# A change to a kernel

A Trainium2 kernel in raw Bass. Each change is traced through the code before it is run; then its result is given, and at the end why.

## The inputs

The reference program's inputs, by name, type and shape:

~~~text
x: float32 [32, 64, 1024]
cond_128: float32 [32, 128]
L0_cond_W0: float32 [128, 128]
L0_cond_b0: float32 [128]
L0_cond_W1: float32 [128, 128]
L0_cond_b1: float32 [128]
L0_cond_W2: float32 [128, 8]
L0_cond_b2: float32 [8]
L0_cond_weight: float32 [8, 64, 64, 1]
L0_cond_bias_k: float32 [8, 64]
L0_ffn_W_base: float32 [1024, 1024]
L0_ffn_gate_W: float32 [8, 1024]
L0_ffn_A: float32 [8, 8, 1024]
L0_ffn_B: float32 [8, 1024, 8]
~~~

## The kernel

This version passes the check below.

~~~python
import concourse.bass as bass
from concourse import mybir
from contextlib import ExitStack
F32 = mybir.dt.float32
F32R = mybir.dt.float32r
U32 = mybir.dt.uint32
I32 = mybir.dt.int32
ACT = mybir.ActivationFunctionType
ALU = mybir.AluOpType
AX = mybir.AxisListType
P = 128
BATCH, CH, D = 32, 64, 1024
TOK = BATCH * CH
TILES = TOK // P
PAIRS = TILES // 2
KC = D // P
K = 8
E, R = 8, 8
ER = E * R
SCALING = 2.0
HID = 128
GZ = E + ER
OG = P // K
NG = CH // OG
G = 3
WIDTH = [364, 366, 366]
FIRST = [0, 364, 730]
NCOL = GZ + D
assert sum(WIDTH) == NCOL
SKIP = [GZ, 0, 0]
OUT0 = [0, WIDTH[0] - GZ, WIDTH[0] - GZ + WIDTH[1]]
OUTN = [WIDTH[0] - GZ, WIDTH[1], WIDTH[2]]
C_EMB, C_W0, C_W1, C_W2 = 0, 32, 160, 288
C_B0, C_B1, C_B2 = 296, 297, 298
C_MLP = 306
C_BK = 306
C_WL = C_BK + P
C_ALL = C_WL + NG * P
PC = 2
PIECES = G * KC // PC
PER_G = KC // PC
def build(nc, x, xt, wext, bt, small, out):
    x_t = x.rearrange("b c h -> (b c) h").rearrange("(t p) h -> t p h", p=P)
    out_t = out.rearrange("b c h -> (b c) h").rearrange("(t p) h -> t p h", p=P)
    with ExitStack() as ctx:
        def sb(name, shape, dt=F32):
            return ctx.enter_context(nc.sbuf_tensor(name, shape, dt))
        def ps(name):
            return ctx.enter_context(nc.psum_tensor(name, [P, 512], F32))
        def sem(name):
            return ctx.enter_context(nc.semaphore(name))
        w_raw = sb("w_raw", [P, KC * NCOL])
        w_hi = sb("w_hi", [P, KC * NCOL], F32R)
        w_lo = sb("w_lo", [P, KC * NCOL], F32R)
        fold = sb("fold", [P, PC * max(WIDTH)])
        w_part = sb("w_part", [P, NCOL])
        w_sum = sb("w_sum", [P, NCOL])
        b_hi = sb("b_hi", [P, D], F32R)
        b_lo = sb("b_lo", [P, D], F32R)
        xt_raw = sb("xt_raw", [P, 2, D])
        xt_hi = sb("xt_hi", [P, 2, D], F32R)
        xt_lo = sb("xt_lo", [P, 2, D], F32R)
        x_nat = sb("x_nat", [P, 2, D])
        z_hi = sb("z_hi", [P, NCOL], F32R)
        z_lo = sb("z_lo", [P, NCOL], F32R)
        out_sb = sb("out_sb", [P, 2, D])
        agg = sb("agg", [P, TILES, CH])
        blk_hi = sb("blk_hi", [P, 2, P], F32R)
        blk_lo = sb("blk_lo", [P, 2, P], F32R)
        bias = sb("bias", [P, TILES])
        par = sb("par", [P, C_ALL])
        act_g = sb("act_g", [P, 2, BATCH])
        ones = sb("ones", [P, P])
        att_max = sb("att_max", [BATCH, 1])
        att_exp = sb("att_exp", [BATCH, K])
        att_sum = sb("att_sum", [BATCH, 1])
        att_inv = sb("att_inv", [BATCH, 1])
        att_rep = sb("att_rep", [BATCH, OG, K])
        att_t = sb("att_t", [P, BATCH])
        att_diag = sb("att_diag", [P, OG, BATCH])
        ident32 = sb("ident32", [BATCH, BATCH])
        group_mask = sb("group_mask", [P, OG])
        ident = sb("ident", [P, P])
        ident_r = sb("ident_r", [P, P], F32R)
        expert_i = sb("expert_i", [P, E], I32)
        expert_no = sb("expert_no", [P, E])
        logits = sb("logits", [P, E])
        z_a = sb("z_a", [P, ER])
        top = sb("top", [P, 8])
        top_at = sb("top_at", [P, 8], U32)
        onehot = sb("onehot", [P, 2, E])
        ratio = sb("ratio", [P, 1])
        denom = sb("denom", [P, 1])
        weight = sb("weight", [P, 2])
        gate_a = sb("gate_a", [P, E])
        gate = sb("gate", [P, E])
        lora = sb("lora", [P, ER])
        lora_split = sb("lora_split", [P, 2, ER], F32R)
        lora_t = sb("lora_t", [P, P], F32R)
        z_ps = [ps(f"z_ps{g}") for g in range(G)]
        o_ps = [ps(f"o_ps{g}") for g in range(G)]
        t_ps = ps("t_ps")
        s_ps = ps("s_ps")
        mlp_loaded = sem("mlp_loaded")
        par_loaded = sem("par_loaded")
        bt_loaded = sem("bt_loaded")
        xt_loaded = [sem("xt_loaded_even"), sem("xt_loaded_odd")]
        xn_loaded = [sem("xn_loaded_even"), sem("xn_loaded_odd")]
        w_loaded = [sem(f"w_loaded{n}") for n in range(PIECES)]
        out_stored = [sem("out_stored_even"), sem("out_stored_odd")]
        consts = sem("consts")
        zeros_ready = sem("zeros_ready")
        expert_ready = sem("expert_ready")
        ident_ready = sem("ident_ready")
        mlp_mm = sem("mlp_mm")
        mlp_g = sem("mlp_g")
        att_step = sem("att_step")
        att_exped = sem("att_exped")
        att_mm = sem("att_mm")
        diag_ready = sem("diag_ready")
        bias_mm = sem("bias_mm")
        bias_ready = sem("bias_ready")
        agg_mm = sem("agg_mm")
        agg_ready = sem("agg_ready")
        w_hi_ready = sem("w_hi_ready")
        w_lo_ready = sem("w_lo_ready")
        fold_step = sem("fold_step")
        fold_g2 = sem("fold_g2")
        sum_mm = sem("sum_mm")
        sum_ready = sem("sum_ready")
        b_hi_ready = sem("b_hi_ready")
        b_lo_ready = sem("b_lo_ready")
        x_hi_ready = sem("x_hi_ready")
        x_lo_ready = sem("x_lo_ready")
        x_biased = sem("x_biased")
        z_done = sem("z_done")
        z_hi_ready = sem("z_hi_ready")
        z_lo_ready = sem("z_lo_ready")
        blk_hi_ready = sem("blk_hi_ready")
        blk_lo_ready = sem("blk_lo_ready")
        o_done = sem("o_done")
        gate_step = sem("gate_step")
        ratio_ready = sem("ratio_ready")
        lora_t_mm = sem("lora_t_mm")
        lora_t_ready = sem("lora_t_ready")
        main_done = sem("main_done")
        evacuated = sem("evacuated")
        GATE_STEPS = 13
        def w_cols(w, g, k):
            at = KC * FIRST[g] + k * WIDTH[g]
            return w[:, at:at + WIDTH[g]]
        def piece(w, n):
            g, q = n // PER_G, n % PER_G
            at = KC * FIRST[g] + q * PC * WIDTH[g]
            return w[:, at:at + PC * WIDTH[g]]
        def z_cols(z, g):
            return z[:, FIRST[g]:FIRST[g] + WIDTH[g]]
        block = ctx.enter_context(nc.Block())
        @block.sync
        def _(sp):
            def load_xt(t, parity):
                sp.dma_start(xt_raw[:, parity, :], xt[t]).then_inc(xt_loaded[parity], 16)
            def load_xn(t, parity):
                sp.dma_start(x_nat[:, parity, :], x_t[t]).then_inc(xn_loaded[parity], 16)
            sp.dma_start(par[:, 0:C_MLP], small[:, 0:C_MLP]).then_inc(mlp_loaded, 16)
            load_xt(0, 0)
            for n in range(PIECES):
                sp.dma_start(piece(w_raw, n), piece(wext, n)).then_inc(w_loaded[n], 16)
                if n == 1:
                    sp.dma_start(par[:, C_MLP:C_ALL], small[:, C_MLP:C_ALL]).then_inc(par_loaded, 16)
                if n == 7:
                    load_xt(1, 1)
            for half in range(2):
                sp.dma_start(out_sb[half * ER:(half + 1) * ER, 0, :], bt).then_inc(bt_loaded, 16)
            load_xn(0, 0)
            load_xn(1, 1)
            def step(j, parity, load=True):
                t = 2 * j + parity
                if load:
                    sp.wait_ge(x_lo_ready, t)
                    load_xt(t + 1, 1 - parity)
                sp.wait_ge(evacuated, G * t)
                sp.dma_start(out_t[t - 1], out_sb[:, 1 - parity, :]).then_inc(out_stored[1 - parity], 16)
                if load:
                    load_xn(t + 1, 1 - parity)
            step(0, 1)
            with sp.Fori(1, PAIRS - 1) as j:
                step(j, 0)
                step(j, 1)
            step(PAIRS - 1, 0)
            step(PAIRS - 1, 1, load=False)
            for g in range(G):
                sp.wait_ge(evacuated, G * (TILES - 1) + g + 1)
                cols = slice(OUT0[g], OUT0[g] + OUTN[g])
                sp.dma_start(out_t[TILES - 1][:, cols], out_sb[:, 1, cols]).then_inc(out_stored[1], 16)
            sp.wait_ge(out_stored[0], PAIRS * 16)
            sp.wait_ge(out_stored[1], (PAIRS - 1 + G) * 16)
        @block.gpsimd
        def _(pool):
            nc.gpsimd.memset(ones[:, :], 1.0).then_inc(consts, 1)
            nc.gpsimd.memset(ident32[:, :], 0.0).then_inc(consts, 1)
            nc.gpsimd.memset(group_mask[:, :], 1.0).then_inc(consts, 1)
            nc.gpsimd.memset(ident[:, :], 0.0).then_inc(consts, 1)
            nc.gpsimd.memset(blk_hi[:, :, :].bitcast(U32), 0).then_inc(zeros_ready, 1)
            nc.gpsimd.memset(blk_lo[:, :, :].bitcast(U32), 0).then_inc(zeros_ready, 1)
            pool.wait_ge(consts, 4)
            nc.gpsimd.affine_select(out=ident32[:, :], in_=ident32[:, :], compare_op=ALU.not_equal, fill=1.0,
                                    base=0, pattern=[[-1, BATCH]], channel_multiplier=1).then_inc(consts, 1)
            nc.gpsimd.affine_select(out=group_mask[:, :], in_=group_mask[:, :], compare_op=ALU.is_ge, fill=0.0,
                                    base=0, pattern=[[-K, OG]], channel_multiplier=1).then_inc(consts, 1)
            pool.wait_ge(consts, 6)
            nc.gpsimd.affine_select(out=group_mask[:, :], in_=group_mask[:, :], compare_op=ALU.is_ge, fill=0.0,
                                    base=K - 1, pattern=[[K, OG]], channel_multiplier=-1).then_inc(consts, 1)
            nc.gpsimd.affine_select(out=ident[:, :], in_=ident[:, :], compare_op=ALU.not_equal, fill=1.0,
                                    base=0, pattern=[[-1, P]], channel_multiplier=1).then_inc(consts, 1)
            nc.gpsimd.iota(expert_i[:, :], pattern=[[1, E]], base=0, channel_multiplier=0).then_inc(consts, 1)
            pool.wait_ge(consts, 9)
            nc.gpsimd.tensor_copy(expert_no[:, :], expert_i[:, :]).then_inc(expert_ready, 1)
            def x_low(t, parity):
                pool.wait_ge(x_hi_ready, t + 1)
                nc.gpsimd.tensor_tensor(xt_lo[:, parity, :], xt_raw[:, parity, :],
                                        xt_hi[:, parity, :].bitcast(F32), ALU.subtract).then_inc(x_lo_ready, 1)
            def fold_group(g):
                width = PC * WIDTH[g]
                n0 = PER_G * g
                pool.wait_ge(w_loaded[n0], 16)
                for q in range(1, PER_G):
                    pool.wait_ge(w_loaded[n0 + q], 16)
                    if q > 1:
                        pool.wait_ge(fold_step, n0 + q - 1)
                    nc.gpsimd.tensor_tensor(fold[:, 0:width], piece(w_raw, n0) if q == 1 else fold[:, 0:width],
                                            piece(w_raw, n0 + q), ALU.add).then_inc(fold_step, 1)
                pool.wait_ge(fold_step, n0 + PER_G - 1)
                nc.gpsimd.tensor_tensor(z_cols(w_part, g), fold[:, 0:WIDTH[g]], fold[:, WIDTH[g]:width],
                                        ALU.add).then_inc(fold_step, 1)
            def step(j, parity):
                t = 2 * j + parity
                x_low(t + 1, 1 - parity)
            x_low(0, 0)
            fold_group(0)
            x_low(1, 1)
            fold_group(1)
            step(0, 1)
            with pool.Fori(1, PAIRS - 1) as j:
                step(j, 0)
                step(j, 1)
            step(PAIRS - 1, 0)
        @block.scalar
        def _(act):
            def x_high(j, parity, first=False):
                t = 2 * j + parity
                act.wait_ge(xt_loaded[parity], (j + 1) * 16)
                if not first:
                    act.wait_ge(z_done, G * (t - 1))
                nc.scalar.activation(xt_hi[:, parity, :], xt_raw[:, parity, :], ACT.Copy).then_inc(x_hi_ready, 1)
            def w_high(n):
                act.wait_ge(w_loaded[n], 16)
                nc.scalar.activation(piece(w_hi, n), piece(w_raw, n), ACT.Copy).then_inc(w_hi_ready, 1)
            def z_high(t, g, first=False):
                act.wait_ge(z_done, G * t + g + 1)
                if not first:
                    act.wait_ge(o_done, G * (t - 1) + g + 1)
                nc.scalar.activation(z_cols(z_hi, g), z_ps[g][:, 0:WIDTH[g]], ACT.Copy).then_inc(z_hi_ready, 1)
            def block_high(t, parity, first=False):
                if not first:
                    act.wait_ge(o_done, G * (t - 1))
                for s in range(2):
                    rows = slice(CH * s, CH * (s + 1))
                    nc.scalar.activation(blk_hi[rows, parity, rows],
                                         agg[rows, bass.ds(t, 1), :].rearrange("p t c -> p (t c)"),
                                         ACT.Copy).then_inc(blk_hi_ready, 1)
            def sum_copy(g):
                act.wait_ge(sum_mm, g + 1)
                nc.scalar.activation(z_cols(w_sum, g), s_ps[:, 0:WIDTH[g]], ACT.Copy).then_inc(sum_ready, 1)
            def step(j, parity, last=False):
                t = 2 * j + parity
                z_high(t - 1, 2)
                act.wait_ge(lora_t_mm, t)
                nc.scalar.activation(lora_t[:, :], t_ps[:, 0:P], ACT.Copy).then_inc(lora_t_ready, 1)
                if not last:
                    x_high(j + parity, 1 - parity)
                z_high(t, 0)
                block_high(t, parity)
                z_high(t, 1)
                ratio_exp(t)
            def ratio_exp(t):
                act.wait_ge(gate_step, GATE_STEPS * t + 3)
                nc.scalar.activation(ratio[:, 0:1], top[:, 0:1], ACT.Exp, bias=top[:, 1:2],
                                     scale=-1.0).then_inc(ratio_ready, 1)
            nc.scalar.preload_act_table(ACT.Gelu)
            act.wait_ge(mlp_loaded, 16)
            for layer, at in ((0, C_B0), (1, C_B1)):
                act.wait_ge(mlp_mm, layer + 1)
                nc.scalar.activation(act_g[:, layer, :], s_ps[:, BATCH * layer:BATCH * (layer + 1)], ACT.Gelu,
                                     bias=par[:, at:at + 1]).then_inc(mlp_g, 1)
            nc.scalar.preload_act_table(ACT.Exp)
            act.wait_ge(att_step, 1)
            nc.scalar.activation(att_exp[:, :], s_ps[0:BATCH, 64:64 + K], ACT.Exp, bias=att_max[:, 0:1],
                                 accum_out=att_sum[:, 0:1]).then_inc(att_exped, 1)
            x_high(0, 0, first=True)
            for n in range(PER_G + 1):
                w_high(n)
            for g in range(NG):
                act.wait_ge(agg_mm, g + 1)
                src = (o_ps + [t_ps])[g][0:CH, :].rearrange("p (o t s) -> p t o s", o=OG, s=2)[:, :, :, 0]
                nc.scalar.activation(agg[0:CH, :, OG * g:OG * (g + 1)], src, ACT.Copy).then_inc(agg_ready, 1)
                w_high(PER_G + 1 + g)
            act.wait_ge(zeros_ready, 2)
            act.wait_ge(agg_ready, 2 * NG)
            block_high(0, 0, first=True)
            z_high(0, 0, first=True)
            sum_copy(0)
            x_high(0, 1, first=True)
            for n in range(2 * PER_G + 1, PIECES):
                w_high(n)
            z_high(0, 1, first=True)
            act.wait_ge(consts, 8)
            nc.scalar.activation(ident_r[:, :], ident[:, :], ACT.Copy).then_inc(ident_ready, 1)
            ratio_exp(0)
            act.wait_ge(bt_loaded, 32)
            nc.scalar.activation(b_hi[:, :], out_sb[:, 0, :], ACT.Copy).then_inc(b_hi_ready, 1)
            z_high(0, 2, first=True)
            act.wait_ge(lora_t_mm, 1)
            nc.scalar.activation(lora_t[:, :], t_ps[:, 0:P], ACT.Copy).then_inc(lora_t_ready, 1)
            sum_copy(1)
            sum_copy(2)
            x_high(1, 0)
            z_high(1, 0)
            block_high(1, 1, first=True)
            z_high(1, 1)
            ratio_exp(1)
            with act.Fori(1, PAIRS - 1) as j:
                step(j, 0)
                step(j, 1)
            step(PAIRS - 1, 0)
            step(PAIRS - 1, 1, last=True)
            z_high(TILES - 1, 2)
            act.wait_ge(lora_t_mm, TILES)
            nc.scalar.activation(lora_t[:, :], t_ps[:, 0:P], ACT.Copy).then_inc(lora_t_ready, 1)
        @block.vector
        def _(dve):
            def w_low(n):
                dve.wait_ge(w_hi_ready, n + 1)
                nc.vector.tensor_tensor(piece(w_lo, n), piece(w_raw, n), piece(w_hi, n).bitcast(F32),
                                        ALU.subtract).then_inc(w_lo_ready, 1)
            def z_low(t, g):
                dve.wait_ge(z_hi_ready, G * t + g + 1)
                nc.vector.tensor_tensor(z_cols(z_lo, g), z_ps[g][:, 0:WIDTH[g]], z_cols(z_hi, g).bitcast(F32),
                                        ALU.subtract).then_inc(z_lo_ready, 1)
            def block_low(t, parity):
                dve.wait_ge(blk_hi_ready, 2 * t + 2)
                for s in range(2):
                    rows = slice(CH * s, CH * (s + 1))
                    nc.vector.tensor_tensor(blk_lo[rows, parity, rows],
                                            agg[rows, bass.ds(t, 1), :].rearrange("p t c -> p (t c)"),
                                            blk_hi[rows, parity, rows].bitcast(F32),
                                            ALU.subtract).then_inc(blk_lo_ready, 1)
            def x_bias(j, parity):
                t = 2 * j + parity
                dve.wait_ge(xn_loaded[parity], (j + 1) * 16)
                nc.vector.scalar_tensor_tensor(x_nat[:, parity, :], w_sum[:, GZ:NCOL], bias[:, bass.ds(t, 1)],
                                               x_nat[:, parity, :], ALU.mult, ALU.add).then_inc(x_biased, 1)
            def gating(t, first=False):
                base = GATE_STEPS * t
                dve.wait_ge(o_done, G * t + 1)
                nc.vector.scalar_tensor_tensor(logits[:, :], w_sum[:, 0:E], bias[:, bass.ds(t, 1)],
                                               o_ps[0][:, 0:E], ALU.mult, ALU.add).then_inc(gate_step, 1)
                dve.wait_ge(gate_step, base + 1)
                nc.vector.scalar_tensor_tensor(z_a[:, :], w_sum[:, E:GZ], bias[:, bass.ds(t, 1)],
                                               o_ps[0][:, E:GZ], ALU.mult, ALU.add).then_inc(gate_step, 1)
                nc.vector.max(top[:, :], logits[:, :]).then_inc(gate_step, 1)
                dve.wait_ge(ratio_ready, t + 1)
                nc.vector.tensor_scalar(denom[:, :], ratio[:, :], 1.0, 1.0 / SCALING,
                                        ALU.add, ALU.mult).then_inc(gate_step, 1)
                nc.vector.max_index(top_at[:, :], top[:, :], logits[:, :]).then_inc(gate_step, 1)
                dve.wait_ge(gate_step, base + 4)
                nc.vector.reciprocal(weight[:, 0:1], denom[:, :]).then_inc(gate_step, 1)
                dve.wait_ge(gate_step, base + 5)
                nc.vector.tensor_tensor(onehot[:, :, :], expert_no[:, None, :].to_broadcast([P, 2, E]),
                                        top_at[:, 0:2, None].to_broadcast([P, 2, E]),
                                        ALU.is_equal).then_inc(gate_step, 1)
                dve.wait_ge(gate_step, base + 6)
                nc.vector.tensor_tensor(weight[:, 1:2], weight[:, 0:1], ratio[:, :],
                                        ALU.mult).then_inc(gate_step, 1)
                dve.wait_ge(gate_step, base + 7)
                nc.vector.tensor_scalar(gate_a[:, :], onehot[:, 0, :], weight[:, 0:1], None,
                                        ALU.mult).then_inc(gate_step, 1)
                dve.wait_ge(gate_step, base + 9)
                nc.vector.scalar_tensor_tensor(gate[:, :], onehot[:, 1, :], weight[:, 1:2], gate_a[:, :],
                                               ALU.mult, ALU.add).then_inc(gate_step, 1)
                dve.wait_ge(gate_step, base + 10)
                nc.vector.tensor_tensor(lora[:, :].rearrange("p (e r) -> p e r", r=R),
                                        z_a[:, :].rearrange("p (e r) -> p e r", r=R),
                                        gate[:, :, None].to_broadcast([P, E, R]),
                                        ALU.mult).then_inc(gate_step, 1)
                dve.wait_ge(gate_step, base + 11)
                nc.vector.tensor_copy(lora_split[:, 0, :], lora[:, :]).then_inc(gate_step, 1)
                dve.wait_ge(gate_step, base + 12)
                nc.vector.tensor_tensor(lora_split[:, 1, :], lora[:, :], lora_split[:, 0, :].bitcast(F32),
                                        ALU.subtract).then_inc(gate_step, 1)
            def add_out(j, parity, first=False):
                t = 2 * j + parity
                dve.wait_ge(x_biased, t + 1)
                if not first:
                    dve.wait_ge(out_stored[parity], j * 16)
                for g in range(G):
                    cols = slice(OUT0[g], OUT0[g] + OUTN[g])
                    dve.wait_ge(main_done, G * t + g + 1)
                    nc.vector.tensor_tensor(out_sb[:, parity, cols], o_ps[g][:, SKIP[g]:SKIP[g] + OUTN[g]],
                                            x_nat[:, parity, cols], ALU.add).then_inc(evacuated, 1)
            def step(j, parity, early=False):
                t = 2 * j + parity
                z_low(t - 1, 2)
                x_bias(j, parity)
                z_low(t, 0)
                add_out(j - 1 + parity, 1 - parity, first=early)
                block_low(t, parity)
                z_low(t, 1)
                gating(t)
            dve.wait_ge(mlp_mm, 3)
            nc.vector.tensor_reduce(att_max[:, 0:1], s_ps[0:BATCH, 64:64 + K], AX.X, ALU.max,
                                    negate=True).then_inc(att_step, 1)
            dve.wait_ge(att_exped, 1)
            nc.vector.reciprocal(att_inv[:, :], att_sum[:, :]).then_inc(att_step, 1)
            dve.wait_ge(att_step, 2)
            nc.vector.tensor_scalar(att_rep[:, :, :], att_exp[:, None, :].to_broadcast([BATCH, OG, K]),
                                    att_inv[:, 0:1], None, ALU.mult).then_inc(att_step, 1)
            dve.wait_ge(att_mm, 1)
            nc.vector.tensor_copy(att_t[:, :], s_ps[:, 96:96 + BATCH]).then_inc(att_step, 1)
            dve.wait_ge(att_step, 4)
            dve.wait_ge(consts, 7)
            nc.vector.tensor_tensor(att_diag[:, :, :], group_mask[:, :, None].to_broadcast([P, OG, BATCH]),
                                    att_t[:, None, :].to_broadcast([P, OG, BATCH]),
                                    ALU.mult).then_inc(diag_ready, 1)
            for n in range(PER_G):
                w_low(n)
            dve.wait_ge(bias_mm, 1)
            for s in range(2):
                rows = slice(CH * s, CH * (s + 1))
                src = s_ps[rows, 128:128 + BATCH].rearrange("p (t s) -> p t s", s=2)[:, :, s]
                nc.vector.tensor_copy(bias[rows, :], src).then_inc(bias_ready, 1)
            for g in range(NG):
                dve.wait_ge(agg_mm, g + 1)
                src = (o_ps + [t_ps])[g][CH:P, :].rearrange("p (o t s) -> p t o s", o=OG, s=2)[:, :, :, 1]
                nc.vector.tensor_copy(agg[CH:P, :, OG * g:OG * (g + 1)], src).then_inc(agg_ready, 1)
                w_low(PER_G + g)
            block_low(0, 0)
            z_low(0, 0)
            for n in range(2 * PER_G, PIECES):
                w_low(n)
            z_low(0, 1)
            dve.wait_ge(expert_ready, 1)
            dve.wait_ge(bias_ready, 2)
            dve.wait_ge(sum_ready, 1)
            gating(0)
            g = G - 1
            nc.vector.tensor_reduce(z_cols(w_part, g),
                                    w_raw[:, KC * FIRST[g]:KC * NCOL].rearrange("p (k n) -> p n k", k=KC),
                                    AX.X, ALU.add).then_inc(fold_g2, 1)
            dve.wait_ge(b_hi_ready, 1)
            nc.vector.tensor_tensor(b_lo[:, :], out_sb[:, 0, :], b_hi[:, :].bitcast(F32),
                                    ALU.subtract).then_inc(b_lo_ready, 1)
            z_low(0, 2)
            dve.wait_ge(sum_ready, G)
            x_bias(0, 0)
            z_low(1, 0)
            add_out(0, 0, first=True)
            x_bias(0, 1)
            block_low(1, 1)
            z_low(1, 1)
            gating(1)
            step(1, 0, early=True)
            step(1, 1)
            with dve.Fori(2, PAIRS) as j:
                step(j, 0)
                step(j, 1)
            z_low(TILES - 1, 2)
            add_out(PAIRS - 1, 1)
        @block.tensor
        def _(pe):
            def z_group(t, parity, g, chunks=range(KC), by_piece=False, first=False):
                if not first:
                    pe.wait_ge(z_lo_ready, G * (t - 1) + g + 1)
                for k in chunks:
                    if by_piece and k % PC == 0:
                        pe.wait_ge(w_hi_ready, PER_G * g + k // PC + 1)
                        pe.wait_ge(w_lo_ready, PER_G * g + k // PC + 1)
                    hi = xt_hi[:, parity, k * P:(k + 1) * P]
                    lo = xt_lo[:, parity, k * P:(k + 1) * P]
                    dst = z_ps[g][:, 0:WIDTH[g]]
                    nc.tensor.matmul(dst, hi, w_cols(w_hi, g, k), start=(k == 0), stop=False)
                    nc.tensor.matmul(dst, hi, w_cols(w_lo, g, k), start=False, stop=False)
                    last = nc.tensor.matmul(dst, lo, w_cols(w_hi, g, k), start=False, stop=(k == KC - 1))
                if k == KC - 1:
                    last.then_inc(z_done, 1)
            def o_group(t, parity, g, first=False):
                pe.wait_ge(z_lo_ready, G * t + g + 1)
                if g == 0:
                    pe.wait_ge(blk_lo_ready, 2 * (t + 1))
                if not first:
                    pe.wait_ge(evacuated, G * (t - 1) + g + 1)
                dst = o_ps[g][:, 0:WIDTH[g]]
                nc.tensor.matmul(dst, blk_hi[:, parity, :], z_cols(z_hi, g), start=True, stop=False,
                                 skip_group_check=True)
                nc.tensor.matmul(dst, blk_hi[:, parity, :], z_cols(z_lo, g), start=False, stop=False,
                                 skip_group_check=True)
                nc.tensor.matmul(dst, blk_lo[:, parity, :], z_cols(z_hi, g), start=False, stop=False,
                                 skip_group_check=True).then_inc(o_done, 1)
            def lora_groups(t, groups=range(G)):
                pe.wait_ge(lora_t_ready, t + 1)
                for g in groups:
                    cols = slice(OUT0[g], OUT0[g] + OUTN[g])
                    dst = o_ps[g][:, SKIP[g]:SKIP[g] + OUTN[g]]
                    nc.tensor.matmul(dst, lora_t[:, :], b_hi[:, cols], start=False, stop=False,
                                     skip_group_check=True)
                    nc.tensor.matmul(dst, lora_t[:, :], b_lo[:, cols], start=False, stop=True,
                                     skip_group_check=True).then_inc(main_done, 1)
            def transpose_lora(t):
                pe.wait_ge(gate_step, GATE_STEPS * (t + 1))
                nc.tensor.matmul(t_ps[:, 0:P], lora_split[:, :, :].rearrange("p a c -> p (a c)"), ident_r[:, :],
                                 start=True, stop=True).then_inc(lora_t_mm, 1)
            def step(j, parity):
                t = 2 * j + parity
                pe.wait_ge(x_lo_ready, t + 1)
                z_group(t, parity, 0)
                o_group(t - 1, 1 - parity, 2)
                lora_groups(t - 1)
                z_group(t, parity, 1)
                o_group(t, parity, 0)
                z_group(t, parity, 2)
                o_group(t, parity, 1)
                transpose_lora(t)
            def row_sums(g):
                if g > 0:
                    pe.wait_ge(sum_ready, g)
                nc.tensor.matmul(s_ps[:, 0:WIDTH[g]], ones[:, :], z_cols(w_part, g),
                                 start=True, stop=True).then_inc(sum_mm, 1)
            pe.wait_ge(mlp_loaded, 16)
            nc.tensor.matmul(s_ps[:, 0:BATCH], par[:, C_W0:C_W0 + HID], par[:, C_EMB:C_EMB + BATCH],
                             start=True, stop=True).then_inc(mlp_mm, 1)
            pe.wait_ge(mlp_g, 1)
            nc.tensor.matmul(s_ps[:, BATCH:2 * BATCH], par[:, C_W1:C_W1 + HID], act_g[:, 0, :],
                             start=True, stop=True).then_inc(mlp_mm, 1)
            pe.wait_ge(mlp_g, 2)
            pe.wait_ge(consts, 1)
            nc.tensor.matmul(s_ps[0:BATCH, 64:64 + K], act_g[:, 1, :], par[:, C_W2:C_W2 + K],
                             start=True, stop=False)
            nc.tensor.matmul(s_ps[0:BATCH, 64:64 + K], ones[0:1, 0:BATCH], par[0:1, C_B2:C_B2 + K],
                             start=False, stop=True).then_inc(mlp_mm, 1)
            pe.wait_ge(att_step, 3)
            pe.wait_ge(consts, 5)
            nc.tensor.matmul(s_ps[:, 96:96 + BATCH], att_rep[:, :, :].rearrange("b o k -> b (o k)"),
                             ident32[:, :], start=True, stop=True).then_inc(att_mm, 1)
            pe.wait_ge(x_lo_ready, 1)
            z_group(0, 0, 0, by_piece=True, first=True)
            pe.wait_ge(att_step, 4)
            pe.wait_ge(par_loaded, 16)
            nc.tensor.matmul(s_ps[:, 128:128 + BATCH], par[0:K, C_BK:C_BK + P], att_t[0:K, :],
                             start=True, stop=True).then_inc(bias_mm, 1)
            pe.wait_ge(diag_ready, 1)
            for g in range(NG):
                nc.tensor.matmul((o_ps + [t_ps])[g][:, :], par[:, C_WL + P * g:C_WL + P * (g + 1)],
                                 att_diag[:, :, :].rearrange("p o b -> p (o b)"),
                                 start=True, stop=True).then_inc(agg_mm, 1)
            pe.wait_ge(fold_step, PER_G)
            pe.wait_ge(bias_ready, 2)
            row_sums(0)
            z_group(0, 0, 1, by_piece=True, first=True)
            pe.wait_ge(agg_ready, 2 * NG)
            o_group(0, 0, 0, first=True)
            z_group(0, 0, 2, by_piece=True, first=True)
            o_group(0, 0, 1, first=True)
            pe.wait_ge(ident_ready, 1)
            transpose_lora(0)
            pe.wait_ge(x_lo_ready, 2)
            z_group(1, 1, 0)
            o_group(0, 0, 2, first=True)
            pe.wait_ge(b_lo_ready, 1)
            lora_groups(0)
            pe.wait_ge(fold_step, 2 * PER_G)
            row_sums(1)
            pe.wait_ge(fold_g2, 1)
            row_sums(2)
            z_group(1, 1, 1)
            o_group(1, 1, 0)
            z_group(1, 1, 2)
            o_group(1, 1, 1)
            transpose_lora(1)
            with pe.Fori(1, PAIRS) as j:
                step(j, 0)
                step(j, 1)
            lora_groups(TILES - 1, groups=range(G - 1))
            o_group(TILES - 1, 1, G - 1)
            lora_groups(TILES - 1, groups=range(G - 1, G))
def kernel(**inputs):
    import numpy as np
    import concourse.bacc as bacc
    from concourse import mybir as mb
    from concourse.bass_utils import run_bass_kernel_spmd
    a = {k: np.asarray(v) for k, v in inputs.items()}
    wt = np.concatenate([a["L0_ffn_gate_W"], a["L0_ffn_A"].reshape(ER, D), a["L0_ffn_W_base"]], axis=0).T
    wt = wt.reshape(KC, P, NCOL).transpose(1, 0, 2)
    wext = np.concatenate([wt[:, :, f:f + n].reshape(P, KC * n) for f, n in zip(FIRST, WIDTH)], axis=1)
    bt = a["L0_ffn_B"].transpose(0, 2, 1).reshape(ER, D)
    small = np.zeros((P, C_ALL), np.float32)
    small[:, C_EMB:C_EMB + BATCH] = a["cond_128"].T
    small[:, C_W0:C_W0 + HID] = a["L0_cond_W0"]
    small[:, C_W1:C_W1 + HID] = a["L0_cond_W1"]
    small[:, C_W2:C_W2 + K] = a["L0_cond_W2"]
    small[:, C_B0] = a["L0_cond_b0"]
    small[:, C_B1] = a["L0_cond_b1"]
    small[0, C_B2:C_B2 + K] = a["L0_cond_b2"]
    for s in range(2):
        small[0:K, C_BK + CH * s:C_BK + CH * (s + 1)] = a["L0_cond_bias_k"]
    wl = a["L0_cond_weight"].reshape(K, NG, OG, CH).transpose(2, 0, 1, 3)
    wl = wl.reshape(P, NG, 1, CH)
    small[:, C_WL:C_ALL] = np.concatenate([wl, wl], axis=2).reshape(P, NG * P)
    xt = a["x"].reshape(TILES, P, KC, P).transpose(0, 3, 2, 1).reshape(TILES, P, D)
    nc = bacc.Bacc("TRN2", target_bir_lowering=False, num_devices=1)
    arrays = {"x_in": a["x"], "xt_in": xt, "wext_in": wext, "bt_in": bt, "small_in": small}
    arrays = {k: np.ascontiguousarray(v) for k, v in arrays.items()}
    aps = [nc.dram_tensor(k, v.shape, mb.dt.from_np(v.dtype), kind="ExternalInput").ap() for k, v in arrays.items()]
    out = nc.dram_tensor("out_0", (BATCH, CH, D), mb.dt.float32, kind="ExternalOutput").ap()
    build(nc, *aps, out)
    r = run_bass_kernel_spmd(nc, [arrays], core_ids=[0])
    return r.results[0]["out_0"]
~~~

## The check

Each version is built for the chip and then run in the instruction-level simulator with its race detector on. The run must end, and the outputs must be finite and agree with the reference within bounds. A version can fail by a data race, a semaphore race, a deadlock, NaN or inf, wrong values, a read of memory that it has not written, or a refusal by the build. The simulator fills memory that was never written with NaN and refuses most reads of bytes that still belong to an earlier tile.

## Change 1, to the kernel above

~~~diff
--- before.py
+++ after.py
@@ -54,6 +54,8 @@
         w_lo = sb("w_lo", [P, KC * NCOL], F32R)
         fold = sb("fold", [P, PC * max(WIDTH)])
         w_part = sb("w_part", [P, NCOL])
+        part_hi = sb("part_hi", [P, NCOL], F32R)
+        part_lo = sb("part_lo", [P, NCOL], F32R)
         w_sum = sb("w_sum", [P, NCOL])
         b_hi = sb("b_hi", [P, D], F32R)
         b_lo = sb("b_lo", [P, D], F32R)
@@ -70,7 +72,8 @@
         bias = sb("bias", [P, TILES])
         par = sb("par", [P, C_ALL])
         act_g = sb("act_g", [P, 2, BATCH])
-        ones = sb("ones", [P, P])
+        ones = sb("ones", [1, BATCH])
+        ones_r = sb("ones_r", [P, P], F32R)
         att_max = sb("att_max", [BATCH, 1])
         att_exp = sb("att_exp", [BATCH, K])
         att_sum = sb("att_sum", [BATCH, 1])
@@ -122,16 +125,20 @@
         bias_ready = sem("bias_ready")
         agg_mm = sem("agg_mm")
         agg_ready = sem("agg_ready")
+        w0_hi_ready = sem("w0_hi_ready")
         w_hi_ready = sem("w_hi_ready")
         w_lo_ready = sem("w_lo_ready")
         fold_step = sem("fold_step")
-        fold_g2 = sem("fold_g2")
+        part_hi_ready = sem("part_hi_ready")
+        part_lo_ready = sem("part_lo_ready")
         sum_mm = sem("sum_mm")
         sum_ready = sem("sum_ready")
         b_hi_ready = sem("b_hi_ready")
         b_lo_ready = sem("b_lo_ready")
         x_hi_ready = sem("x_hi_ready")
         x_lo_ready = sem("x_lo_ready")
+        x0_hi_ready = sem("x0_hi_ready")
+        x01_lo_ready = sem("x01_lo_ready")
         x_biased = sem("x_biased")
         z_done = sem("z_done")
         z_hi_ready = sem("z_hi_ready")
@@ -166,25 +173,30 @@
             load_xt(0, 0)
             for n in range(PIECES):
                 sp.dma_start(piece(w_raw, n), piece(wext, n)).then_inc(w_loaded[n], 16)
-                if n == 1:
+                if n == PER_G - 1:
                     sp.dma_start(par[:, C_MLP:C_ALL], small[:, C_MLP:C_ALL]).then_inc(par_loaded, 16)
-                if n == 7:
+                if n == 2 * PER_G - 1:
                     load_xt(1, 1)
             for half in range(2):
                 sp.dma_start(out_sb[half * ER:(half + 1) * ER, 0, :], bt).then_inc(bt_loaded, 16)
             load_xn(0, 0)
             load_xn(1, 1)
-            def step(j, parity, load=True):
+            def step(j, parity, load=True, early=False):
                 t = 2 * j + parity
                 if load:
-                    sp.wait_ge(x_lo_ready, t)
+                    if early:
+                        sp.wait_ge(x01_lo_ready, t)
+                    else:
+                        sp.wait_ge(x_lo_ready, t - 2)
                     load_xt(t + 1, 1 - parity)
                 sp.wait_ge(evacuated, G * t)
                 sp.dma_start(out_t[t - 1], out_sb[:, 1 - parity, :]).then_inc(out_stored[1 - parity], 16)
                 if load:
                     load_xn(t + 1, 1 - parity)
-            step(0, 1)
-            with sp.Fori(1, PAIRS - 1) as j:
+            step(0, 1, early=True)
+            step(1, 0, early=True)
+            step(1, 1)
+            with sp.Fori(2, PAIRS - 1) as j:
                 step(j, 0)
                 step(j, 1)
             step(PAIRS - 1, 0)
@@ -198,6 +210,7 @@
         @block.gpsimd
         def _(pool):
             nc.gpsimd.memset(ones[:, :], 1.0).then_inc(consts, 1)
+            nc.gpsimd.memset(ones_r[:, :].bitcast(F32), 1.0).then_inc(zeros_ready, 1)
             nc.gpsimd.memset(ident32[:, :], 0.0).then_inc(consts, 1)
             nc.gpsimd.memset(group_mask[:, :], 1.0).then_inc(consts, 1)
             nc.gpsimd.memset(ident[:, :], 0.0).then_inc(consts, 1)
@@ -217,7 +230,7 @@
             pool.wait_ge(consts, 9)
             nc.gpsimd.tensor_copy(expert_no[:, :], expert_i[:, :]).then_inc(expert_ready, 1)
             def x_low(t, parity):
-                pool.wait_ge(x_hi_ready, t + 1)
+                pool.wait_ge(x_hi_ready, t)
                 nc.gpsimd.tensor_tensor(xt_lo[:, parity, :], xt_raw[:, parity, :],
                                         xt_hi[:, parity, :].bitcast(F32), ALU.subtract).then_inc(x_lo_ready, 1)
             def fold_group(g):
@@ -233,13 +246,14 @@
                 pool.wait_ge(fold_step, n0 + PER_G - 1)
                 nc.gpsimd.tensor_tensor(z_cols(w_part, g), fold[:, 0:WIDTH[g]], fold[:, WIDTH[g]:width],
                                         ALU.add).then_inc(fold_step, 1)
+                pool.wait_ge(part_hi_ready, g + 1)
+                nc.gpsimd.tensor_tensor(z_cols(part_lo, g), z_cols(w_part, g), z_cols(part_hi, g).bitcast(F32),
+                                        ALU.subtract).then_inc(part_lo_ready, 1)
             def step(j, parity):
                 t = 2 * j + parity
                 x_low(t + 1, 1 - parity)
-            x_low(0, 0)
-            fold_group(0)
-            x_low(1, 1)
-            fold_group(1)
+            for g in range(G):
+                fold_group(g)
             step(0, 1)
             with pool.Fori(1, PAIRS - 1) as j:
                 step(j, 0)
@@ -269,6 +283,9 @@
                     nc.scalar.activation(blk_hi[rows, parity, rows],
                                          agg[rows, bass.ds(t, 1), :].rearrange("p t c -> p (t c)"),
                                          ACT.Copy).then_inc(blk_hi_ready, 1)
+            def part_high(g):
+                act.wait_ge(fold_step, PER_G * (g + 1))
+                nc.scalar.activation(z_cols(part_hi, g), z_cols(w_part, g), ACT.Copy).then_inc(part_hi_ready, 1)
             def sum_copy(g):
                 act.wait_ge(sum_mm, g + 1)
                 nc.scalar.activation(z_cols(w_sum, g), s_ps[:, 0:WIDTH[g]], ACT.Copy).then_inc(sum_ready, 1)
@@ -294,26 +311,30 @@
                 nc.scalar.activation(act_g[:, layer, :], s_ps[:, BATCH * layer:BATCH * (layer + 1)], ACT.Gelu,
                                      bias=par[:, at:at + 1]).then_inc(mlp_g, 1)
             nc.scalar.preload_act_table(ACT.Exp)
+            w_high(1)
             act.wait_ge(att_step, 1)
             nc.scalar.activation(att_exp[:, :], s_ps[0:BATCH, 64:64 + K], ACT.Exp, bias=att_max[:, 0:1],
                                  accum_out=att_sum[:, 0:1]).then_inc(att_exped, 1)
-            x_high(0, 0, first=True)
-            for n in range(PER_G + 1):
-                w_high(n)
+            w_high(2)
+            w_high(3)
+            z_high(0, 0, first=True)
             for g in range(NG):
                 act.wait_ge(agg_mm, g + 1)
                 src = (o_ps + [t_ps])[g][0:CH, :].rearrange("p (o t s) -> p t o s", o=OG, s=2)[:, :, :, 0]
                 nc.scalar.activation(agg[0:CH, :, OG * g:OG * (g + 1)], src, ACT.Copy).then_inc(agg_ready, 1)
-                w_high(PER_G + 1 + g)
-            act.wait_ge(zeros_ready, 2)
+                w_high(PER_G + g)
+                if g == 1:
+                    part_high(0)
+            act.wait_ge(zeros_ready, 3)
             act.wait_ge(agg_ready, 2 * NG)
             block_high(0, 0, first=True)
-            z_high(0, 0, first=True)
             sum_copy(0)
             x_high(0, 1, first=True)
-            for n in range(2 * PER_G + 1, PIECES):
+            for n in range(2 * PER_G, PIECES):
                 w_high(n)
-            z_high(0, 1, first=True)
+                if n == 2 * PER_G + 1:
+                    z_high(0, 1, first=True)
+            part_high(1)
             act.wait_ge(consts, 8)
             nc.scalar.activation(ident_r[:, :], ident[:, :], ACT.Copy).then_inc(ident_ready, 1)
             ratio_exp(0)
@@ -323,9 +344,10 @@
             act.wait_ge(lora_t_mm, 1)
             nc.scalar.activation(lora_t[:, :], t_ps[:, 0:P], ACT.Copy).then_inc(lora_t_ready, 1)
             sum_copy(1)
+            x_high(1, 0)
+            part_high(2)
+            z_high(1, 0)
             sum_copy(2)
-            x_high(1, 0)
-            z_high(1, 0)
             block_high(1, 1, first=True)
             z_high(1, 1)
             ratio_exp(1)
@@ -339,8 +361,12 @@
             nc.scalar.activation(lora_t[:, :], t_ps[:, 0:P], ACT.Copy).then_inc(lora_t_ready, 1)
         @block.vector
         def _(dve):
+            def x_low(t, hi_ready):
+                dve.wait_ge(hi_ready, 1)
+                nc.vector.tensor_tensor(xt_lo[:, t, :], xt_raw[:, t, :],
+                                        xt_hi[:, t, :].bitcast(F32), ALU.subtract).then_inc(x01_lo_ready, 1)
             def w_low(n):
-                dve.wait_ge(w_hi_ready, n + 1)
+                dve.wait_ge(w0_hi_ready if n == 0 else w_hi_ready, max(n, 1))
                 nc.vector.tensor_tensor(piece(w_lo, n), piece(w_raw, n), piece(w_hi, n).bitcast(F32),
                                         ALU.subtract).then_inc(w_lo_ready, 1)
             def z_low(t, g):
@@ -417,14 +443,22 @@
                 block_low(t, parity)
                 z_low(t, 1)
                 gating(t)
+            dve.wait_ge(xt_loaded[0], 16)
+            nc.vector.tensor_copy(xt_hi[:, 0, :], xt_raw[:, 0, :]).then_inc(x0_hi_ready, 1)
+            x_low(0, x0_hi_ready)
+            dve.wait_ge(w_loaded[0], 16)
+            nc.vector.tensor_copy(piece(w_hi, 0), piece(w_raw, 0)).then_inc(w0_hi_ready, 1)
+            w_low(0)
             dve.wait_ge(mlp_mm, 3)
             nc.vector.tensor_reduce(att_max[:, 0:1], s_ps[0:BATCH, 64:64 + K], AX.X, ALU.max,
                                     negate=True).then_inc(att_step, 1)
+            w_low(1)
             dve.wait_ge(att_exped, 1)
             nc.vector.reciprocal(att_inv[:, :], att_sum[:, :]).then_inc(att_step, 1)
             dve.wait_ge(att_step, 2)
             nc.vector.tensor_scalar(att_rep[:, :, :], att_exp[:, None, :].to_broadcast([BATCH, OG, K]),
                                     att_inv[:, 0:1], None, ALU.mult).then_inc(att_step, 1)
+            w_low(2)
             dve.wait_ge(att_mm, 1)
             nc.vector.tensor_copy(att_t[:, :], s_ps[:, 96:96 + BATCH]).then_inc(att_step, 1)
             dve.wait_ge(att_step, 4)
@@ -432,38 +466,35 @@
             nc.vector.tensor_tensor(att_diag[:, :, :], group_mask[:, :, None].to_broadcast([P, OG, BATCH]),
                                     att_t[:, None, :].to_broadcast([P, OG, BATCH]),
                                     ALU.mult).then_inc(diag_ready, 1)
-            for n in range(PER_G):
-                w_low(n)
+            w_low(3)
             dve.wait_ge(bias_mm, 1)
             for s in range(2):
                 rows = slice(CH * s, CH * (s + 1))
                 src = s_ps[rows, 128:128 + BATCH].rearrange("p (t s) -> p t s", s=2)[:, :, s]
                 nc.vector.tensor_copy(bias[rows, :], src).then_inc(bias_ready, 1)
+            z_low(0, 0)
             for g in range(NG):
                 dve.wait_ge(agg_mm, g + 1)
                 src = (o_ps + [t_ps])[g][CH:P, :].rearrange("p (o t s) -> p t o s", o=OG, s=2)[:, :, :, 1]
                 nc.vector.tensor_copy(agg[CH:P, :, OG * g:OG * (g + 1)], src).then_inc(agg_ready, 1)
                 w_low(PER_G + g)
             block_low(0, 0)
-            z_low(0, 0)
+            x_low(1, x_hi_ready)
             for n in range(2 * PER_G, PIECES):
                 w_low(n)
-            z_low(0, 1)
+                if n == 2 * PER_G + 1:
+                    z_low(0, 1)
             dve.wait_ge(expert_ready, 1)
             dve.wait_ge(bias_ready, 2)
             dve.wait_ge(sum_ready, 1)
             gating(0)
-            g = G - 1
-            nc.vector.tensor_reduce(z_cols(w_part, g),
-                                    w_raw[:, KC * FIRST[g]:KC * NCOL].rearrange("p (k n) -> p n k", k=KC),
-                                    AX.X, ALU.add).then_inc(fold_g2, 1)
             dve.wait_ge(b_hi_ready, 1)
             nc.vector.tensor_tensor(b_lo[:, :], out_sb[:, 0, :], b_hi[:, :].bitcast(F32),
                                     ALU.subtract).then_inc(b_lo_ready, 1)
             z_low(0, 2)
+            z_low(1, 0)
             dve.wait_ge(sum_ready, G)
             x_bias(0, 0)
-            z_low(1, 0)
             add_out(0, 0, first=True)
             x_bias(0, 1)
             block_low(1, 1)
@@ -483,7 +514,6 @@
                     pe.wait_ge(z_lo_ready, G * (t - 1) + g + 1)
                 for k in chunks:
                     if by_piece and k % PC == 0:
-                        pe.wait_ge(w_hi_ready, PER_G * g + k // PC + 1)
                         pe.wait_ge(w_lo_ready, PER_G * g + k // PC + 1)
                     hi = xt_hi[:, parity, k * P:(k + 1) * P]
                     lo = xt_lo[:, parity, k * P:(k + 1) * P]
@@ -521,7 +551,7 @@
                                  start=True, stop=True).then_inc(lora_t_mm, 1)
             def step(j, parity):
                 t = 2 * j + parity
-                pe.wait_ge(x_lo_ready, t + 1)
+                pe.wait_ge(x_lo_ready, t - 1)
                 z_group(t, parity, 0)
                 o_group(t - 1, 1 - parity, 2)
                 lora_groups(t - 1)
@@ -533,8 +563,10 @@
             def row_sums(g):
                 if g > 0:
                     pe.wait_ge(sum_ready, g)
-                nc.tensor.matmul(s_ps[:, 0:WIDTH[g]], ones[:, :], z_cols(w_part, g),
-                                 start=True, stop=True).then_inc(sum_mm, 1)
+                pe.wait_ge(part_lo_ready, g + 1)
+                nc.tensor.matmul(s_ps[:, 0:WIDTH[g]], ones_r[:, :], z_cols(part_hi, g), start=True, stop=False)
+                nc.tensor.matmul(s_ps[:, 0:WIDTH[g]], ones_r[:, :], z_cols(part_lo, g),
+                                 start=False, stop=True).then_inc(sum_mm, 1)
             pe.wait_ge(mlp_loaded, 16)
             nc.tensor.matmul(s_ps[:, 0:BATCH], par[:, C_W0:C_W0 + HID], par[:, C_EMB:C_EMB + BATCH],
                              start=True, stop=True).then_inc(mlp_mm, 1)
@@ -545,14 +577,15 @@
             pe.wait_ge(consts, 1)
             nc.tensor.matmul(s_ps[0:BATCH, 64:64 + K], act_g[:, 1, :], par[:, C_W2:C_W2 + K],
                              start=True, stop=False)
-            nc.tensor.matmul(s_ps[0:BATCH, 64:64 + K], ones[0:1, 0:BATCH], par[0:1, C_B2:C_B2 + K],
+            nc.tensor.matmul(s_ps[0:BATCH, 64:64 + K], ones[:, :], par[0:1, C_B2:C_B2 + K],
                              start=False, stop=True).then_inc(mlp_mm, 1)
+            pe.wait_ge(x01_lo_ready, 1)
+            z_group(0, 0, 0, chunks=range(PC), by_piece=True, first=True)
             pe.wait_ge(att_step, 3)
             pe.wait_ge(consts, 5)
             nc.tensor.matmul(s_ps[:, 96:96 + BATCH], att_rep[:, :, :].rearrange("b o k -> b (o k)"),
                              ident32[:, :], start=True, stop=True).then_inc(att_mm, 1)
-            pe.wait_ge(x_lo_ready, 1)
-            z_group(0, 0, 0, by_piece=True, first=True)
+            z_group(0, 0, 0, chunks=range(PC, KC), by_piece=True, first=True)
             pe.wait_ge(att_step, 4)
             pe.wait_ge(par_loaded, 16)
             nc.tensor.matmul(s_ps[:, 128:128 + BATCH], par[0:K, C_BK:C_BK + P], att_t[0:K, :],
@@ -562,8 +595,8 @@
                 nc.tensor.matmul((o_ps + [t_ps])[g][:, :], par[:, C_WL + P * g:C_WL + P * (g + 1)],
                                  att_diag[:, :, :].rearrange("p o b -> p (o b)"),
                                  start=True, stop=True).then_inc(agg_mm, 1)
-            pe.wait_ge(fold_step, PER_G)
             pe.wait_ge(bias_ready, 2)
+            pe.wait_ge(zeros_ready, 1)
             row_sums(0)
             z_group(0, 0, 1, by_piece=True, first=True)
             pe.wait_ge(agg_ready, 2 * NG)
@@ -572,26 +605,37 @@
             o_group(0, 0, 1, first=True)
             pe.wait_ge(ident_ready, 1)
             transpose_lora(0)
-            pe.wait_ge(x_lo_ready, 2)
+            row_sums(1)
+            pe.wait_ge(x01_lo_ready, 2)
             z_group(1, 1, 0)
             o_group(0, 0, 2, first=True)
             pe.wait_ge(b_lo_ready, 1)
             lora_groups(0)
-            pe.wait_ge(fold_step, 2 * PER_G)
-            row_sums(1)
-            pe.wait_ge(fold_g2, 1)
             row_sums(2)
             z_group(1, 1, 1)
             o_group(1, 1, 0)
             z_group(1, 1, 2)
             o_group(1, 1, 1)
             transpose_lora(1)
-            with pe.Fori(1, PAIRS) as j:
+            with pe.Fori(1, PAIRS - 1) as j:
                 step(j, 0)
                 step(j, 1)
-            lora_groups(TILES - 1, groups=range(G - 1))
-            o_group(TILES - 1, 1, G - 1)
-            lora_groups(TILES - 1, groups=range(G - 1, G))
+            step(PAIRS - 1, 0)
+            t = TILES - 1
+            pe.wait_ge(x_lo_ready, t - 1)
+            z_group(t, 1, 0)
+            o_group(t - 1, 0, 2)
+            lora_groups(t - 1)
+            z_group(t, 1, 1, chunks=range(KC // 2))
+            o_group(t, 1, 0)
+            z_group(t, 1, 1, chunks=range(KC // 2, KC), first=True)
+            z_group(t, 1, 2, chunks=range(KC // 2))
+            o_group(t, 1, 1)
+            transpose_lora(t)
+            z_group(t, 1, 2, chunks=range(KC // 2, KC), first=True)
+            lora_groups(t, groups=range(G - 1))
+            o_group(t, 1, G - 1)
+            lora_groups(t, groups=range(G - 1, G))
 def kernel(**inputs):
     import numpy as np
     import concourse.bacc as bacc
~~~

### Trace

1. The diff in order.
   - Buffers: part_hi, part_lo, ones_r (F32R) added; ones shrinks to [1, 32].
   - Semaphores: w0_hi_ready, part_hi_ready, part_lo_ready, x0_hi_ready, x01_lo_ready added; fold_g2 removed.
   - SP: parameter load moves to n == 3; xt reload waits are rebased; the loop starts at 2.
   - Pool: ones_r memset on zeros_ready; x_low waits x_hi_ready >= t; three fold groups, each with a part_lo subtract.
   - ACT: part_high; w_high starts at 1; z_high and sum_copy move.
   - DVE: tile 0 split, piece 0 split and x_low(1); w_low calls spread out; tensor_reduce removed.
   - PE: w_hi_ready wait dropped; split z_group; two-matmul row_sums; last tile peeled.

2. Weight counts. ACT runs `w_high(1)`, 2, 3, then 4+g for g=0..3, then 8..11, so w_hi_ready equals n after piece n. DVE waits `max(n, 1)`: n=1 waits 1, n=4 waits 4, n=11 waits 11. For n=0 it waits w0_hi_ready >= 1, met by its own tensor_copy. w_low runs 0..11 in order, so w_lo_ready is n+1. PE waits PER_G*g + k//PC + 1: group 0 chunk 2 waits 2, the last chunk pair waits 12. Does dropping the w_hi_ready wait expose w_hi? No: the subtract raising w_lo_ready first waited for that piece of w_hi.

3. x counts. Tile 0 raises x0_hi_ready; tile 1's x_high makes x_hi_ready 1; tile t makes it t. Pool handles t=2..15 and waits t, leaving x_lo_ready at t-1. PE waits t-1: 1 at t=2, 7 at t=8, 14 at t=15. Tiles 0 and 1 use x01_lo_ready 1 and 2. All match.

4. Reuse of xt_raw. SP at t=1 waits x01_lo_ready 1 and loads tile 2 over tile 0; the only readers of tile 0 are now the DVE copy and subtract, and the subtract waited for the copy. At t=2 it waits 2 and loads tile 3 over tile 1. At t=3 it waits x_lo_ready 1, meaning x_low(2) is done, and loads tile 4. At t=4 it waits 2; at t=14 it waits 12, meaning x_low(13). Overwriting xt_hi[0] for tile 2 waits z_done 3, after PE finished tile 0. Pool's xt_lo[0] write waits x_hi_ready 2, behind the same point. No race.

5. Fold. Group g has n0=4g, with three adds and one final add, so fold_step ends at 4(g+1), what part_high waits for. Could group 1's first add overwrite fold while another Pool core still reads it? The Trainium skill's GPSIMD page gives no barrier between consecutive Pool instructions. Here part_hi_ready g+1 stands between, and ACT raised it only after fold_step 4(g+1). Group 2 uses 732 columns, exactly fold's width; it replaces tensor_reduce and w_part[2] still has a writer. part_lo waits part_hi_ready, so part_lo_ready covers both operands of row_sums.

6. ones_r. The increments on zeros_ready are ones_r, blk_hi, blk_lo; ACT waits 3, PE waits 1. Could a blk memset meet the PE wait first? A Pool instruction completes only after all eight cores finish it, and each core takes instructions in order, so ones_r is the first increment. consts numbers are unchanged: 4 memsets, then 5 to 9. `ones[:, :]` is [1, 32], legal as the K=1 stationary operand for mlp_mm 3.

7. Is ones_r acceptable as F32R? It is written as `bitcast(F32)` with 1.0, which needs no rounding. blk_hi is likewise fed to F32R matmuls after a U32 memset, though with value 0 and an integer view. A builder rule on unrounded producers might distinguish these; the Trainium skill does not say. This stays open but is not shown as a fault. part_hi and part_lo are written through F32R views by ACT and Pool, with hi subtracted from the fp32 sum, so precision holds.

8. s_ps. row_sums(0) overwrites columns 0:364, including bias columns 128:160. `pe.wait_ge(bias_ready, 2)` stays before it; att_exp and att_t had been read from s_ps by att_step 3 and 4. The hi and lo matmuls are adjacent, start then stop. While z_ps0 is half accumulated, PE writes s_ps, a separate bank, so z_ps0's written-bits survive.

9. Startup progress. DVE finishes w_low(0) with no ACT help. PE finishes mlp_mm 3, does chunks 0..1 on w_lo_ready 1, then waits att_step 3. DVE's w_low(1) needs ACT's w_high(1), issued before ACT's att_step wait. ACT exp gives att_exped, DVE reaches att_step 3, w_low(2), then att_mm. w_low(3) lets PE finish z_done 1 and bias_mm. ACT's z_high(0,0) and DVE's z_low(0,0) follow; PE reaches agg_mm 4 without them. DVE's last agg copy needs w_low(6), given by ACT at g=2.

10. part_high(0) at g==1 waits only for Pool fold_step 4, whose loads are pieces 0..3. Pool then gives part_lo_ready 1, PE row_sums(0), ACT sum_copy(0), x_high(0,1), DVE x_low(1). PE's group 1 needs w_lo_ready 8, already reached, so z_high(0,1) after w_high(9) finds z_done 2. DVE z_low(0,1) follows w_low(9). gating(0) has o_done 1 from o_group(0,0,0), whose z_lo_ready 1 and blk_lo_ready 2 are given.

11. Next stage. PE transpose(0), then row_sums(1) on sum_ready 1 and part_lo_ready 2. ACT does sum_copy(1), x_high(1,0) on z_done 3 and xt_loaded[0] 32, part_high(2), z_high(1,0) on z_done 4 and o_done 1. PE's row_sums(2) follows lora_groups(0), needing z_lo_ready 3, b_lo_ready and lora_t_ready 1, none behind sum_copy(2). DVE does z_low(1,0) before waiting sum_ready 3, so z_lo order stays (0,2), (1,0). z_low(1,0) may overwrite z_lo because z_high(1,0) waited o_done 1. No cycle.

12. Last tile, t=15. z_group(15,1,1) first half has k=3 last, so no increment; the second half gives z_done 47 and the third group 48. `first=True` on a second half skips only a wait its first half made. transpose_lora(15) needs gating(15), which needs z_high(15,1) and o_done 46, not z group 2. o_group(15,1) waits z_lo_ready 47, available. Then ACT z_high(15,2), lora_t_ready 16, lora_groups, o_group 2, lora_groups 2. Other PE writes between halves hit o_ps and t_ps banks only. main_done ends at 48.

13. Space in KiB per partition: weights 102.8, x buffers 32, w_part, w_sum, part and z pairs 25.7, fold 2.9, b and out_sb 16, agg, blk and par 9.7, the rest about 7; near 196 against about 208. It fits.

14. Weighing. No count, reuse or cycle fails. The riskiest new access is the reload of xt_raw[0] over tile 0, closed by `sp.wait_ge(x01_lo_ready, t)`. The remaining doubt is the build's treatment of ones_r written through an F32 view. A pass is forecast.

Verdict before the run: it passes the check (chance of passing: 79 in 100).

### Result

The version passed the check.

## Why change 1 passed

A near version failed with a semaphore race:

~~~text
SemaphoreRace: DVE (I-479) waits for semaphore $135 w_hi_ready >= 1, which can be met by DVE (I-477) (incremented it to 1) and also by Activation (I-229) (incremented it to 2): on hardware the wait may pass after either.
~~~

From that version to this one (the hunks that bear on the fault; 9 others are left out):

~~~diff
--- before.py
+++ after.py
@@ -126,4 +126,5 @@
         agg_mm = sem("agg_mm")
         agg_ready = sem("agg_ready")
+        w0_hi_ready = sem("w0_hi_ready")
         w_hi_ready = sem("w_hi_ready")
         w_lo_ready = sem("w_lo_ready")
@@ -354,10 +362,10 @@
         @block.vector
         def _(dve):
-            def x_low(t, parity):
-                dve.wait_ge(x_hi_ready, t + 1)
-                nc.vector.tensor_tensor(xt_lo[:, parity, :], xt_raw[:, parity, :],
-                                        xt_hi[:, parity, :].bitcast(F32), ALU.subtract).then_inc(x_lo_ready, 1)
+            def x_low(t, hi_ready):
+                dve.wait_ge(hi_ready, 1)
+                nc.vector.tensor_tensor(xt_lo[:, t, :], xt_raw[:, t, :],
+                                        xt_hi[:, t, :].bitcast(F32), ALU.subtract).then_inc(x01_lo_ready, 1)
             def w_low(n):
-                dve.wait_ge(w_hi_ready, n + 1)
+                dve.wait_ge(w0_hi_ready if n == 0 else w_hi_ready, max(n, 1))
                 nc.vector.tensor_tensor(piece(w_lo, n), piece(w_raw, n), piece(w_hi, n).bitcast(F32),
                                         ALU.subtract).then_inc(w_lo_ready, 1)
@@ -437,8 +445,8 @@
                 gating(t)
             dve.wait_ge(xt_loaded[0], 16)
-            nc.vector.tensor_copy(xt_hi[:, 0, :], xt_raw[:, 0, :]).then_inc(x_hi_ready, 1)
-            x_low(0, 0)
+            nc.vector.tensor_copy(xt_hi[:, 0, :], xt_raw[:, 0, :]).then_inc(x0_hi_ready, 1)
+            x_low(0, x0_hi_ready)
             dve.wait_ge(w_loaded[0], 16)
-            nc.vector.tensor_copy(piece(w_hi, 0), piece(w_raw, 0)).then_inc(w_hi_ready, 1)
+            nc.vector.tensor_copy(piece(w_hi, 0), piece(w_raw, 0)).then_inc(w0_hi_ready, 1)
             w_low(0)
             dve.wait_ge(mlp_mm, 3)
@@ -507,5 +515,4 @@
                 for k in chunks:
                     if by_piece and k % PC == 0:
-                        pe.wait_ge(w_hi_ready, PER_G * g + k // PC + 1)
                         pe.wait_ge(w_lo_ready, PER_G * g + k // PC + 1)
                     hi = xt_hi[:, parity, k * P:(k + 1) * P]
~~~

Pieces of `w_hi` now have two writers: DVE copies piece 0, and ACT's `w_high` writes pieces 1 to 11. DVE's `w_low(0)` reads the piece DVE has just written. The Trainium skill's VectorE page says that same-engine read after write needs a semaphore.

The near version raised `w_hi_ready` from both engines. ACT's `w_high(1)` waits for `w_loaded[1]` and ACT's earlier MLP work, never for DVE's copy. So `w_hi_ready >= 1` could be met by DVE (I-477) or by Activation (I-229), which is the pair the message names. If ACT's increment came first, the subtract could read `piece(w_hi, 0)` before the copy had landed; that outcome was not run. The deciding rule comes from the message: a wait must not be meetable by an increment that it does not count, unless that increment is ordered after the wait or after the increments that the wait counts.

The passing version gives DVE's copy its own semaphore, `w0_hi_ready`, and `w_low` selects it by `w0_hi_ready if n == 0 else w_hi_ready`. Then `w_hi_ready` has ACT as its only incrementer, in order, and `max(n, 1)` makes count n mean pieces 1 to n. PE's former wait on the mixed counter is gone. `w_lo_ready`, raised only by DVE after each subtract has waited for its `w_hi` piece, covers both operands.

On a chip. No chip run of this version is shown, and a pass in the simulator leaves that open.

The trace in hindsight. The forecast was right. Step 2 decided it: it recounts `w_hi_ready` as n after ACT's piece n, gives piece 0's wait to `w0_hi_ready`, and shows that `w_lo_ready` covers the dropped PE wait. It does not ask what a shared counter would allow, and step 14 names the reload of `xt_raw` as the riskiest access instead of the split of writers. The result settles step 7's open doubt: the build accepts `ones_r` written through `bitcast(F32)`. It also agrees with the progress argument of steps 9 to 12 and the space sum of step 13. No step rested on left-out lines.

To carry over. When a change moves the first of a series of writes to another engine, check whether both engines still raise the same semaphore. If an increment that a wait does not count can meet the wait in place of one that it counts, and is ordered neither after the wait nor after the increments that it counts, the count no longer says which write is done, and giving each engine its own semaphore with the waits rebased, as here, cures it.
